# A change to a kernel

A Trainium2 kernel in raw Bass. Each change is traced through the code before it is run; then its result is given, and at the end why.

## The reference

~~~python
import numpy as np
import jax
import jax.numpy as jnp
def _softmax(x, axis=-1):
    return jax.nn.softmax(x, axis=axis)
def _gelu(x):
    return jax.nn.gelu(x, approximate=True)
def _silu(x):
    return jax.nn.silu(x)
def _sigmoid(x):
    return jax.nn.sigmoid(x)
def _layernorm(x, axis=-1, eps=1e-05):
    m = jnp.mean(x, axis=axis, keepdims=True)
    v = jnp.var(x, axis=axis, keepdims=True)
    return (x - m) / jnp.sqrt(v + eps)
def _scatter_add(tgt, idx, src, axis=0):
    return tgt.at[idx].add(src)
def _segment_sum(src, seg, n):
    return jax.ops.segment_sum(src, seg, n)
kernel_name = 'mk_adj_resnorm_d1_adj_r2_49085e'
def setup_inputs(seed: int=0):
    np.random.seed(seed)
    _w = jnp.asarray
    def _rec_inputs():
        import jax
        import jax.numpy as jnp
        _gk = jax.random.key(seed)
        x = -0.0006008 + 1.001 * jax.random.normal(jax.random.fold_in(_gk, 1), (8192, 128), jnp.float32)
        _a = jax.random.bernoulli(jax.random.fold_in(_gk, 2), 0.000976562, (8192, 8192))
        _a = jnp.logical_or(_a, jnp.eye(8192, dtype=bool))
        _af = _a.astype(jnp.float32)
        _af = _af * jax.random.uniform(jax.random.fold_in(_gk, 3), (8192, 8192), jnp.float32, 0.05, 1)
        adj = _af
        return (x, adj)
    x, adj = _rec_inputs()
    def _L0_gnn_setup():
        import jax, jax.numpy as jnp
        import numpy as np
        N = 5000
        F = 128
        key = jax.random.key(seed)
        k1, k2 = jax.random.split(key)
        x = jax.random.normal(k1, (N, F), dtype=jnp.float32)
        A = jax.random.uniform(k2, (N, N), dtype=jnp.float32)
        W = jnp.ones((F,), dtype=jnp.float32)
        return {'input': x, 'A': A, 'W': W}
    _L0_gnn_all = _L0_gnn_setup()
    _L0_gnn_in = {k: v for k, v in _L0_gnn_all.items() if k in ('W',)}
    del _L0_gnn_all
    return {'x': x, 'adj': adj, 'L0_gnn_W': _L0_gnn_in['W']}
def reference(x, adj, L0_gnn_W):
    import jax
    import jax.numpy as jnp
    def _L0_gnn_ref(input, A, W):
        import jax, jax.numpy as jnp
        import numpy as np
        N = 5000
        F = 128
        hidden = input * W
        return A @ hidden
    x = _layernorm(x + _L0_gnn_ref(x, adj, L0_gnn_W), axis=-1)
    return x
_drawn_inputs = setup_inputs
def setup_inputs(seed=0):
    import zlib
    import numpy as np
    out = dict(_drawn_inputs(seed))
    spreads = {'L0_gnn_W': (1.0, 0.2)}
    factors = {}
    for name, (base, spread) in spreads.items():
        noise = np.random.default_rng([zlib.crc32(name.encode()), seed]).standard_normal(out[name].shape)
        drawn = base * np.exp(spread * noise) if base else spread * noise
        out[name] = jnp.asarray(drawn.astype(out[name].dtype))
    for name, factor in factors.items():
        out[name] = (out[name] * factor).astype(out[name].dtype)
    return out
~~~

## The kernel

This version passes the check below.

~~~python
from contextlib import ExitStack
import concourse.bass as bass
from concourse import mybir
F32 = mybir.dt.float32
F32R = mybir.dt.float32r
U16 = mybir.dt.uint16
ALU = mybir.AluOpType
ACT = mybir.ActivationFunctionType
P = 128
ROWS = 512
CHUNKS = 4
EPS = 1e-5
LINE = 2048
RAW = 8
HI = 3
LO = 3
XRING = 4
RESID = 2
BANKS = 7
FIRST = 6
FINE = 4
HALVED = 28
LAG = 3
APART = 10
WARM = (7, 3)
LAST = 3
ON_PE = 2
WEIGH_AFTER = 3
PLANES_AFTER = 4
TURN_AFTER = 4
DMA_TURN_AFTER = 5 + RAW
SOONER = 8
JOIN_AFTER = 14
STATS_AFTER = 15
ROOT_AFTER = 17
NORM_AFTER = 18
STORE_AFTER = 28
def tile_at(t, tpg):
    if t < FIRST * tpg:
        return t % FIRST, t // FIRST
    return t // tpg, t % tpg
def resnorm_program(nc, x, head, adj, w, ident, xT, out):
    _, TPG, F = x.shape
    F //= CHUNKS
    TILES = FINE + adj.shape[0]
    GROUPS = TILES // TPG
    BLOCKS = ROWS // P
    assert F == P and GROUPS == TPG and CHUNKS * F == ROWS
    assert FINE <= min(FIRST, RAW) and (FINE + HALVED) % RAW == 0 and FIRST < BANKS
    PACED = FINE + HALVED
    assert LAG < CHUNKS
    def last_tile(g):
        return FIRST * (TPG - 1) + g if g < FIRST else (g + 1) * TPG - 1
    def epilogue_from(g):
        if g == 0:
            return last_tile(FIRST - 1)
        return max(last_tile(g), epilogue_from(g - 1) + APART)
    def by_dma(g):
        return g < GROUPS - ON_PE
    def epilogue_of(t, after):
        return [g for g in range(GROUPS - 1) if epilogue_from(g) + after == t]
    def turned_of(t, after):
        return [g for g in range(GROUPS - 1)
                if epilogue_from(g) + after - (0 if by_dma(g) else SOONER) == t]
    def parts(n):
        return [slice(i * CHUNKS // n, (i + 1) * CHUNKS // n) for i in range(n)]
    def pieces(t):
        return parts(CHUNKS if t < FINE else 2 if t < PACED else 1)
    def high_pieces(t):
        return parts(CHUNKS if t < PACED else 1)
    def made(t, i=None):
        done = sum(len(pieces(u)) for u in range(min(t, PACED))) + max(t - FINE - HALVED, 0)
        return done + (len(pieces(t)) if i is None else i + 1)
    def high_made(t, chunks):
        done = sum(len(high_pieces(u)) for u in range(min(t, PACED))) + max(t - FINE - HALVED, 0)
        return done + (chunks.stop if t < PACED else 1)
    def turn_of(g, b0=0):
        return g - (GROUPS - ON_PE) + (2 if b0 else 1)
    WHOLE = [(g, 0, BLOCKS) for g in range(GROUPS - 1)]
    HALVES = [(GROUPS - 1, 0, BLOCKS // 2), (GROUPS - 1, BLOCKS // 2, BLOCKS)]
    def unit(g, b0):
        return g + (1 if b0 else 0)
    def last_bank(h):
        return (GROUPS + h) % BANKS
    with ExitStack() as ctx:
        def sb(name, shape, dt=F32, align=LINE):
            return ctx.enter_context(nc.sbuf_tensor(name, shape, dt, align_bytes=align))
        def sem(name):
            return ctx.enter_context(nc.semaphore(name))
        x_sb = sb("x_sb", [P, XRING, CHUNKS * F])
        x_hi = sb("x_hi", [P, TPG, CHUNKS * F], F32R)
        x_lo = sb("x_lo", [P, TPG, CHUNKS * F], F32R)
        raw = sb("raw", [P, RAW, CHUNKS, ROWS])
        a_hi = sb("a_hi", [P, HI, CHUNKS, ROWS], F32R)
        a_lo = sb("a_lo", [P, LO, CHUNKS, ROWS], F32R)
        yT = sb("yT", [P, ROWS])
        planes = sb("planes", [P, 2, ROWS], U16)
        turned_planes = sb("turned_planes", [P, 2 * BLOCKS, F], U16)
        z = sb("z", [P, BLOCKS * F])
        x_res = sb("x_res", [P, RESID, ROWS])
        o_sb = sb("o_sb", [P, BLOCKS, F])
        ident_sb = sb("ident_sb", [P, P])
        w_sb = sb("w_sb", [P, 1], align=32)
        stats = sb("stats", [P, BLOCKS, 6], align=32)
        moments = sb("moments", [P, BLOCKS, 2], align=32)
        neg_half = sb("neg_half", [P, BLOCKS], align=32)
        root = sb("root", [P, BLOCKS], align=32)
        rstd0 = sb("rstd0", [P, BLOCKS], align=32)
        newton = sb("newton", [P, BLOCKS], align=32)
        rstd = sb("rstd", [P, BLOCKS], align=32)
        neg_mean = sb("neg_mean", [P, 1], align=32)
        centred = sb("centred", [P, F])
        eps = sb("eps", [P, 1], align=32)
        sums = ctx.enter_context(nc.psum_tensor("sums", [P, BANKS, ROWS], F32))
        turned = ctx.enter_context(nc.psum_tensor("turned", [P, BLOCKS * F], F32))
        def last_turned(b):
            return turned if b < BLOCKS // 2 else sums[:, last_bank(b)]
        def z_of(g, b):
            return (z if by_dma(g) else turned if g < GROUPS - 1 else last_turned(b))[:, b * F:(b + 1) * F]
        def halves_of(words):
            return words[:, :].bitcast(U16).rearrange("p (r h) -> p h r", h=2)
        consts_loaded = sem("consts_loaded")
        x_loaded = [sem(f"x_loaded{i}") for i in range(XRING)]
        res_loaded = [sem(f"res_loaded{i}") for i in range(RESID)]
        first_loaded = [[sem(f"first_loaded{t}_{c}") for c in range(CHUNKS)] for t in range(FINE)]
        half_loaded = [[sem(f"half_loaded{s}_{h}") for h in range(2)] for s in range(RAW)]
        tile_loaded = [sem(f"tile_loaded{s}") for s in range(RAW)]
        first_x_loaded = sem("first_x_loaded")
        zeros_made = sem("zeros_made")
        x_hi_made = sem("x_hi_made")
        x_lo_made = sem("x_lo_made")
        hi_made = sem("hi_made")
        lo_made = sem("lo_made")
        tile_used = sem("tile_used")
        weighed = sem("weighed")
        planes_made = sem("planes_made")
        planes_turned = sem("planes_turned")
        z_made = sem("z_made")
        sums_turned = sem("sums_turned")
        early_turned = sem("early_turned")
        hi_used = sem("hi_used")
        neg_mean_made = sem("neg_mean_made")
        centred_made = sem("centred_made")
        last_row_made = sem("last_row_made")
        eps_made = sem("eps_made")
        half_summed = sem("half_summed")
        half_joined = sem("half_joined")
        stats_made = sem("stats_made")
        moments_made = sem("moments_made")
        neg_half_made = sem("neg_half_made")
        root_made = sem("root_made")
        rstd0_made = sem("rstd0_made")
        newton_made = sem("newton_made")
        rstd_made = sem("rstd_made")
        rows_made = sem("rows_made")
        rows_stored = sem("rows_stored")
        CONSTS = 2 * 16
        def piece_landed(t, i):
            if t < FINE:
                return first_loaded[t][i], 16
            if t < PACED:
                return half_loaded[t % RAW][i], 16 * (t // RAW + (0 if t % RAW < FINE else 1))
            return tile_loaded[t % RAW], 16 * ((t - FINE - HALVED) // RAW + 1)
        def hi_of(t, chunks):
            if t < TILES - 2:
                return a_hi[:, t % HI, chunks]
            return (x_lo if t == TILES - 1 else x_hi)[:, 0:CHUNKS][:, chunks]
        def lo_of(t, chunks):
            if t < TILES - 1:
                return a_lo[:, t % LO, chunks]
            return x_lo[:, CHUNKS:2 * CHUNKS][:, chunks]
        block = ctx.enter_context(nc.Block())
        @block.sync
        def _(sp):
            def load_x(k):
                if k >= XRING:
                    sp.wait_ge(x_lo_made, k - XRING + 1)
                fs = slice(F if k == 0 else 0, CHUNKS * F)
                sp.dma_start(x_sb[:, k % XRING, fs], x[:, k, fs]).then_inc(x_loaded[k % XRING], 16)
            def load(t):
                if t >= RAW:
                    sp.wait_ge(lo_made, made(t - RAW))
                for i, cs in enumerate(pieces(t)):
                    landed, _ = piece_landed(t, i)
                    if t >= FINE:
                        sp.dma_start(raw[:, t % RAW, cs], adj[t - FINE, :, cs]).then_inc(landed, 16)
                    elif (t, i) != (0, 0):
                        sp.dma_start(raw[:, t, i], head[t, i]).then_inc(landed, 16)
            def load_residual(g):
                if g >= RESID:
                    sp.wait_ge(weighed, g - RESID + 1)
                sp.dma_start(x_res[:, g % RESID], xT[g]).then_inc(res_loaded[g % RESID], 16)
            def store(g, b0, b1):
                sp.wait_ge(rows_made, g * BLOCKS + b1)
                sp.dma_start(out[g, :, b0:b1], o_sb[:, b0:b1]).then_inc(rows_stored, 16)
            def turn(g):
                sp.wait_ge(planes_made, g + 1)
                if g:
                    sp.wait_ge(z_made, g)
                sp.dma_start_transpose(turned_planes[:, :, :], planes[:, :, :]).then_inc(planes_turned, 16)
            sp.dma_start(x_sb[:, 0, 0:F], x[:, 0, 0:F]).then_inc(first_x_loaded, 16)
            for t in range(TILES):
                g, k = tile_at(t, TPG)
                if t == 0:
                    load_x(0)
                elif (t + 2) % FIRST == 0 and t + 2 < FIRST * TPG:
                    load_x((t + 2) // FIRST)
                load(t)
                if t == 8 * FIRST:
                    sp.dma_start(w_sb[:, :], w).then_inc(consts_loaded, 16)
                    sp.dma_start(ident_sb[:, :], ident).then_inc(consts_loaded, 16)
                for soon in epilogue_of(t, 0):
                    load_residual(soon)
                if t == TILES - 2 * LAST:
                    load_residual(GROUPS - 1)
                for done in epilogue_of(t, DMA_TURN_AFTER):
                    if by_dma(done):
                        turn(done)
                for done in turned_of(t, STORE_AFTER):
                    store(*WHOLE[done])
            for done in range(GROUPS - 1):
                if done not in [g for t in range(TILES) for g in turned_of(t, STORE_AFTER)]:
                    store(*WHOLE[done])
            store(*HALVES[0])
            store(GROUPS - 1, BLOCKS // 2, BLOCKS - 1)
            sp.wait_ge(rows_stored, 16 * (GROUPS + 2))
        @block.scalar
        def _(act):
            LAST_BLOCK = BLOCKS - 1
            def split_x(k):
                fs = slice(F if k == 0 else 0, CHUNKS * F)
                act.wait_ge(x_loaded[k % XRING], 16 * (k // XRING + 1))
                act.activation(x_hi[:, k, fs], x_sb[:, k % XRING, fs], ACT.Copy).then_inc(x_hi_made, 1)
            def split_tile(t):
                if t >= TILES - 2:
                    act.wait_ge(tile_used, (GROUPS - 1) * TPG + 2 * CHUNKS)
                elif t >= HI:
                    act.wait_ge(lo_made, made(t - HI))
                    act.wait_ge(hi_used, t - HI + 1)
                for i, cs in enumerate(high_pieces(t)):
                    landed, count = piece_landed(t, i * len(pieces(t)) // len(high_pieces(t)))
                    act.wait_ge(landed, count)
                    act.activation(hi_of(t, cs), raw[:, t % RAW, cs], ACT.Copy).then_inc(hi_made, 1)
                    if (t, i) == (0, 0):
                        split_x(0)
            def split_planes(g):
                act.wait_ge(weighed, g + 1)
                if g:
                    act.wait_ge(planes_turned, 16 * g)
                act.activation(planes[:, :, :], halves_of(yT), ACT.Copy).then_inc(planes_made, 1)
            def join_planes(g):
                act.wait_ge(planes_turned, 16 * (g + 1))
                if g:
                    act.wait_ge(rows_made, BLOCKS * g)
                act.activation(halves_of(z), turned_planes[:, :, :], ACT.Copy).then_inc(z_made, 1)
            def take_root(g, b0, b1):
                act.wait_ge(moments_made, g * BLOCKS + b1)
                if g and b0 == 0:
                    act.wait_ge(rstd_made, g)
                act.activation(root[:, b0:b1], moments[:, b0:b1, 1], ACT.Sqrt, bias=eps[:, 0:1])\
                   .then_inc(root_made, 1)
            def last_row():
                g, b = GROUPS - 1, LAST_BLOCK
                act.wait_ge(neg_mean_made, 1)
                act.activation(centred[:, :], z_of(g, b), ACT.Identity, bias=neg_mean[:, 0:1]).then_inc(centred_made, 1)
                act.wait_ge(centred_made, 1)
                act.wait_ge(rstd_made, GROUPS + 1)
                act.wait_ge(rows_stored, 16 * g)
                act.activation(o_sb[:, b], centred[:, :], ACT.Copy, scale=rstd[:, b:b + 1]).then_inc(last_row_made, 1)
                act.wait_ge(last_row_made, 1)
                act.dma_start(out[g, :, b:b + 1], o_sb[:, b:b + 1]).then_inc(rows_stored, 16)
            act.dma_start(raw[:, 0, 0], head[0, 0]).then_inc(first_loaded[0][0], 16)
            act.activation(root[0:1, 0:1], nc.const_aps.tensor(1.0, (1, 1), F32), ACT.Sqrt)
            act.wait_ge(eps_made, 1)
            act.wait_ge(first_x_loaded, 16)
            act.activation(x_hi[:, 0, 0:F], x_sb[:, 0, 0:F], ACT.Copy).then_inc(x_hi_made, 1)
            for t in range(TILES):
                g, k = tile_at(t, TPG)
                split_tile(t)
                if (t + 2) % FIRST == 0 and t + 2 < FIRST * TPG:
                    split_x((t + 2) // FIRST)
                for done in epilogue_of(t, PLANES_AFTER):
                    if by_dma(done):
                        split_planes(done)
                for done in turned_of(t, JOIN_AFTER):
                    if by_dma(done):
                        join_planes(done)
                for done in turned_of(t, ROOT_AFTER):
                    take_root(*WHOLE[done])
            for half in HALVES:
                take_root(*half)
            last_row()
        @block.gpsimd
        def _(pool):
            for k in range(TPG):
                pool.wait_ge(x_hi_made, k + 2)
                if k == TPG - 1:
                    pool.wait_ge(tile_used, 1)
                pool.tensor_tensor(x_lo[:, k], x_sb[:, k % XRING], x_hi[:, k].bitcast(F32), ALU.subtract).then_inc(x_lo_made, 1)
        @block.vector
        def _(vec):
            def split_tile(t):
                if LO <= t < TILES - 1:
                    vec.wait_ge(tile_used, t - LO + 1)
                for i, cs in enumerate(pieces(t)):
                    vec.wait_ge(hi_made, high_made(t, cs))
                    vec.tensor_tensor(lo_of(t, cs), raw[:, t % RAW, cs],
                                      hi_of(t, cs).bitcast(F32), ALU.subtract).then_inc(lo_made, 1)
            def weigh(g):
                vec.wait_ge(tile_used, last_tile(g) + 1 if g < GROUPS - 1 else TILES - LAST)
                vec.wait_ge(res_loaded[g % RESID], 16 * (g // RESID + 1))
                if g == 0:
                    vec.wait_ge(consts_loaded, CONSTS)
                elif by_dma(g - 1):
                    vec.wait_ge(planes_made, g)
                else:
                    vec.wait_ge(sums_turned, turn_of(g - 1))
                vec.scalar_tensor_tensor(out=yT[:, :], in0=sums[:, g % BANKS], scalar=w_sb[:, 0:1],
                                         in1=x_res[:, g % RESID], op0=ALU.mult, op1=ALU.add)\
                   .then_inc(weighed, 1)
            def join(g, b0, b1):
                h = unit(0, b0)
                vec.wait_ge(half_summed, h + 1)
                vec.wait_ge(weighed, GROUPS)
                vec.scalar_tensor_tensor(out=yT[:, b0 * P:b1 * P], in0=sums[:, last_bank(h), b0 * P:b1 * P],
                                         scalar=w_sb[:, 0:1], in1=yT[:, b0 * P:b1 * P],
                                         op0=ALU.mult, op1=ALU.add).then_inc(half_joined, 1)
            def statistics(g, b0, b1):
                for b in range(b0, b1):
                    vec.bn_stats(stats[:, b], z_of(g, b)).then_inc(stats_made, 1)
            def variance(g, b0, b1):
                for b in range(b0, b1):
                    vec.wait_ge(stats_made, g * BLOCKS + b + 1)
                    vec.bn_aggr(moments[:, b], stats[:, b]).then_inc(moments_made, 1)
                vec.wait_ge(moments_made, g * BLOCKS + b1)
                vec.tensor_scalar(neg_half[:, b0:b1], moments[:, b0:b1, 1], -0.5, -0.5 * EPS,
                                  ALU.mult, ALU.add).then_inc(neg_half_made, 1)
            def mean_of_last():
                vec.tensor_scalar(neg_mean[:, :], moments[:, BLOCKS - 1, 0:1], -1.0, None, ALU.mult)\
                   .then_inc(neg_mean_made, 1)
            def refine(g, b0, b1):
                u = unit(g, b0)
                vec.wait_ge(root_made, u + 1)
                vec.reciprocal(rstd0[:, b0:b1], root[:, b0:b1]).then_inc(rstd0_made, 1)
                vec.wait_ge(rstd0_made, u + 1)
                vec.wait_ge(neg_half_made, u + 1)
                vec.tensor_tensor(newton[:, b0:b1], neg_half[:, b0:b1], rstd0[:, b0:b1], ALU.mult)\
                   .then_inc(newton_made, 1)
                vec.wait_ge(newton_made, 2 * u + 1)
                vec.tensor_tensor(newton[:, b0:b1], newton[:, b0:b1], rstd0[:, b0:b1], ALU.mult)\
                   .then_inc(newton_made, 1)
                vec.wait_ge(newton_made, 2 * u + 2)
                vec.scalar_tensor_tensor(out=rstd[:, b0:b1], in0=newton[:, b0:b1], scalar=1.5,
                                         in1=rstd0[:, b0:b1], op0=ALU.add, op1=ALU.mult)\
                   .then_inc(rstd_made, 1)
            def rows(g, b0, b1):
                vec.wait_ge(rstd_made, unit(g, b0) + 1)
                if g:
                    vec.wait_ge(rows_stored, 16 * g)
                for b in range(b0, b1):
                    vec.tensor_scalar(o_sb[:, b], z_of(g, b), moments[:, b, 0:1], rstd[:, b:b + 1],
                                      ALU.subtract, ALU.mult).then_inc(rows_made, 1)
            vec.memset(x_lo[:, TPG - 1].bitcast(F32), 0.0).then_inc(zeros_made, 1)
            vec.memset(eps[:, :], EPS).then_inc(eps_made, 1)
            for t in range(TILES):
                split_tile(t)
                for done in epilogue_of(t, WEIGH_AFTER):
                    weigh(done)
                for done in turned_of(t, STATS_AFTER):
                    if by_dma(done):
                        vec.wait_ge(z_made, done + 1)
                    else:
                        vec.wait_ge(sums_turned, turn_of(done))
                    statistics(done, 0, BLOCKS // 2)
                for done in turned_of(t, STATS_AFTER + 1):
                    statistics(done, BLOCKS // 2, BLOCKS)
                    variance(*WHOLE[done])
                for done in turned_of(t, NORM_AFTER):
                    refine(*WHOLE[done])
                for done in turned_of(t, NORM_AFTER + 1):
                    rows(*WHOLE[done])
            first, second = HALVES
            weigh(GROUPS - 1)
            join(*first)
            vec.wait_ge(sums_turned, turn_of(*first[:2]))
            statistics(*first)
            variance(*first)
            refine(*first)
            rows(*first)
            join(*second)
            vec.wait_ge(early_turned, 1)
            statistics(GROUPS - 1, BLOCKS // 2, BLOCKS - 1)
            vec.wait_ge(sums_turned, turn_of(*second[:2]))
            statistics(GROUPS - 1, BLOCKS - 1, BLOCKS)
            variance(*second)
            mean_of_last()
            refine(*second)
            rows(GROUPS - 1, BLOCKS // 2, BLOCKS - 1)
        @block.tensor
        def _(pe):
            def zeros(n):
                for _ in range(n):
                    pe.matmul(sums[:, BANKS - 1], x_lo[:, TPG - 1, 0:P], x_lo[:, TPG - 1], start=True, stop=True)
            def high_chunk(t, c):
                g, k = tile_at(t, TPG)
                if t % FIRST == 0 and c < 2:
                    pe.wait_ge(x_hi_made, c + 1 if t == 0 else k + 2)
                pe.wait_ge(hi_made, high_made(t, slice(c, c + 1)))
                pe.matmul(sums[:, g % BANKS], x_hi[:, k, c * F:(c + 1) * F], hi_of(t, c),
                          start=(k == 0 and c == 0), stop=False)
            def rest_chunk(t, c):
                g, k = tile_at(t, TPG)
                if g == 0 and c == 0:
                    pe.wait_ge(x_lo_made, k + 1)
                mm = pe.matmul(sums[:, g % BANKS], x_lo[:, k, c * F:(c + 1) * F], hi_of(t, c),
                               start=False, stop=False)
                if c == CHUNKS - 1:
                    mm.then_inc(hi_used, 1)
            def low_chunk(t, c):
                g, k = tile_at(t, TPG)
                pe.wait_ge(lo_made, made(t, c * len(pieces(t)) // CHUNKS))
                mm = pe.matmul(sums[:, g % BANKS], x_hi[:, k, c * F:(c + 1) * F], lo_of(t, c),
                               start=False, stop=False)
                if c == CHUNKS - 1:
                    mm.then_inc(tile_used, 1)
            def first_products():
                zeros(WARM[0])
                high_chunk(0, 0)
                low_chunk(0, 0)
                zeros(WARM[1])
                high_chunk(0, 1)
                rest_chunk(0, 0)
                rest_chunk(0, 1)
                for c in range(2, CHUNKS):
                    high_chunk(0, c)
                    rest_chunk(0, c)
            def paced_products(t):
                for c in range(CHUNKS):
                    high_chunk(t, c)
                    rest_chunk(t, c)
                    behind = t * CHUNKS + c - LAG
                    low_chunk(behind // CHUNKS, behind % CHUNKS)
            def products(t):
                g, k = tile_at(t, TPG)
                bank = g % BANKS
                final = last_tile(g) if g < GROUPS - 1 else TILES - LAST - 1
                if g == 0:
                    pe.wait_ge(x_hi_made, k + 2)
                if k == 0 and g >= BANKS:
                    pe.wait_ge(weighed, g - BANKS + 1)
                pe.wait_ge(hi_made, high_made(t, slice(0, CHUNKS)))
                for c in range(CHUNKS):
                    pe.matmul(sums[:, bank], x_hi[:, k, c * F:(c + 1) * F], hi_of(t, c),
                              start=(k == 0 and c == 0), stop=False)
                for c in range(CHUNKS):
                    rest_chunk(t, c)
                pe.wait_ge(lo_made, made(t))
                for c in range(CHUNKS):
                    mm = pe.matmul(sums[:, bank], x_hi[:, k, c * F:(c + 1) * F], lo_of(t, c),
                                   start=False, stop=(t == final and c == CHUNKS - 1))
                mm.then_inc(tile_used, 1)
            def last_products(t, b0, b1, between=None):
                _, k = tile_at(t, TPG)
                rows = slice(b0 * P, b1 * P)
                bank = last_bank(unit(0, b0))
                pe.wait_ge(hi_made, high_made(t, slice(0, CHUNKS)))
                for c in range(CHUNKS):
                    pe.matmul(sums[:, bank, rows], x_hi[:, k, c * F:(c + 1) * F], hi_of(t, c)[:, rows],
                              start=(t == TILES - LAST and c == 0), stop=False)
                for c in range(CHUNKS):
                    pe.matmul(sums[:, bank, rows], x_lo[:, k, c * F:(c + 1) * F], hi_of(t, c)[:, rows],
                              start=False, stop=False)
                if between:
                    turn(*between)
                pe.wait_ge(lo_made, made(t))
                for c in range(CHUNKS):
                    mm = pe.matmul(sums[:, bank, rows], x_hi[:, k, c * F:(c + 1) * F], lo_of(t, c)[:, rows],
                                   start=False, stop=(t == TILES - 1 and c == CHUNKS - 1))
                return mm
            def turn(g, b0, b1):
                if g < GROUPS - 1:
                    pe.wait_ge(weighed, g + 1)
                else:
                    pe.wait_ge(half_joined, unit(0, b0) + 1)
                if g == GROUPS - ON_PE:
                    pe.wait_ge(consts_loaded, CONSTS)
                elif b0 == 0:
                    pe.wait_ge(rows_made, g * BLOCKS)
                for b in range(b0, b1):
                    mm = pe.transpose(z_of(g, b), yT[:, b * P:(b + 1) * P], ident_sb[:, :])
                    if g == GROUPS - 1 and b0 and b < b1 - 1:
                        mm.then_inc(early_turned, 1)
                mm.then_inc(sums_turned, 1)
            pe.wait_ge(zeros_made, 1)
            first_products()
            for t in range(1, PACED):
                paced_products(t)
            for c in range(CHUNKS - LAG, CHUNKS):
                low_chunk(PACED - 1, c)
            for t in range(PACED, TILES - LAST):
                products(t)
                for done in epilogue_of(t, TURN_AFTER):
                    if not by_dma(done):
                        turn(*WHOLE[done])
            first, second = HALVES
            for t in range(TILES - LAST, TILES):
                mm = last_products(t, *first[1:])
            mm.then_inc(half_summed, 1)
            for t in range(TILES - LAST, TILES):
                mm = last_products(t, *second[1:], between=first if t == TILES - LAST else None)
            mm.then_inc(half_summed, 1)
            turn(*second)
def kernel(x, adj, L0_gnn_W):
    import numpy as np
    import concourse.bacc as bacc
    from concourse.bass_utils import run_bass_kernel_spmd
    n, f = x.shape
    groups, chunks = n // ROWS, n // P
    tiles = chunks // CHUNKS
    adj_t = np.asarray(adj).reshape(groups, ROWS, tiles, CHUNKS, P).transpose(0, 2, 4, 3, 1)
    order = [tile_at(t, tiles) for t in range(groups * tiles)]
    arrays = {
        "x_l": np.ascontiguousarray(np.asarray(x).reshape(chunks, P, f).transpose(1, 0, 2))
               .reshape(P, tiles, CHUNKS * f),
        "head_l": np.stack([adj_t[g, k].transpose(1, 0, 2) for g, k in order[:FINE]]),
        "adj_l": np.stack([adj_t[g, k] for g, k in order[FINE:]]),
        "w_l": np.asarray(L0_gnn_W).reshape(f, 1),
        "ident_l": np.eye(P, dtype=np.float32),
        "xT_l": np.ascontiguousarray(np.asarray(x).reshape(groups, ROWS, f).transpose(0, 2, 1)),
    }
    nc = bacc.Bacc("TRN2", target_bir_lowering=False, num_devices=1)
    aps = [nc.dram_tensor(name, a.shape, F32, kind="ExternalInput").ap() for name, a in arrays.items()]
    out = nc.dram_tensor("out_l", [groups, P, ROWS // P, f], F32, kind="ExternalOutput").ap()
    resnorm_program(nc, *aps, out)
    r = run_bass_kernel_spmd(nc, [arrays], core_ids=[0])
    return r.results[0]["out_l"].transpose(0, 2, 1, 3).reshape(n, f)
~~~

## The check

Each version is built for the chip and then run in the instruction-level simulator with its race detector on. The run must end, and the outputs must be finite and agree with the reference within bounds. A version can fail by a data race, a semaphore race, a deadlock, NaN or inf, wrong values, a read of memory that it has not written, or a refusal by the build. The simulator fills memory that was never written with NaN and refuses most reads of bytes that still belong to an earlier tile.

## Change 1, to the kernel above

~~~diff
--- before.py
+++ after.py
@@ -17,11 +17,11 @@
 XRING = 4
 RESID = 2
 BANKS = 7
-FIRST = 6
+FIRST = 4
 FINE = 4
 HALVED = 28
 LAG = 3
-APART = 10
+APART = 12
 WARM = (7, 3)
 LAST = 3
 ON_PE = 2
@@ -31,10 +31,12 @@
 DMA_TURN_AFTER = 5 + RAW
 SOONER = 8
 JOIN_AFTER = 14
-STATS_AFTER = 15
-ROOT_AFTER = 17
-NORM_AFTER = 18
-STORE_AFTER = 28
+STATS_AFTER = 16
+VARIANCE_AFTER = 18
+ROOT_AFTER = 19
+NORM_AFTER = 20
+ROWS_AFTER = 21
+STORE_AFTER = 31
 def tile_at(t, tpg):
     if t < FIRST * tpg:
         return t % FIRST, t // FIRST
@@ -374,11 +376,14 @@
                     statistics(done, 0, BLOCKS // 2)
                 for done in turned_of(t, STATS_AFTER + 1):
                     statistics(done, BLOCKS // 2, BLOCKS)
+                for done in turned_of(t, VARIANCE_AFTER):
                     variance(*WHOLE[done])
                 for done in turned_of(t, NORM_AFTER):
                     refine(*WHOLE[done])
-                for done in turned_of(t, NORM_AFTER + 1):
-                    rows(*WHOLE[done])
+                for done in turned_of(t, ROWS_AFTER):
+                    rows(done, 0, BLOCKS // 2)
+                for done in turned_of(t, ROWS_AFTER + 1):
+                    rows(done, BLOCKS // 2, BLOCKS)
             first, second = HALVES
             weigh(GROUPS - 1)
             join(*first)
~~~

### Trace

1. The diff, hunk by hunk.
   - `FIRST` 6→4: changes `tile_at`, the `load_x`/`split_x` cadence, `last_tile`, the constants load at `t == 8 * FIRST`, and which `sums` banks fill early.
   - `APART` 10→12: spaces the epilogues.
   - `STATS_AFTER` 16, new `VARIANCE_AFTER` 18, `ROOT_AFTER` 19, `NORM_AFTER` 20, new `ROWS_AFTER` 21, `STORE_AFTER` 31: move work on `stats`, `moments`, `root`, `rstd` and `o_sb`.
   - Vector loop: `variance` gets its own slot, and `rows(*WHOLE[done])` becomes `rows(done, 0, BLOCKS // 2)` then `rows(done, BLOCKS // 2, BLOCKS)`. Touched: `o_sb`, `rstd_made`, `rows_stored`, `rows_made`.

2. Sizes. n = 8192 gives GROUPS = 16, TPG = 16, TILES = 4 + 252 = 256 and BLOCKS = 4. The asserts: `FINE <= min(FIRST, RAW)` is 4 <= 4, 32 % 8 == 0, and 4 < 7. All hold. No buffer shape depends on `FIRST`, so space is unchanged.

3. Tile order. For t < 64, (g, k) = (t % 4, t // 4); at t = 64 the order goes to (4, 0). The last tiles of groups 0..3 are 60..63, that of group 4 is 79. The host builds `order` with the same `tile_at`, so the data agree. PACED = 32 tiles, so the paced products touch only groups 0..3 with k up to 7.

4. Does x arrive in time at the faster cadence? `(t + 2) % FIRST == 0` fires at t = 2, 6, ..., 58 for k = 1..15, and tile 4k first needs k. At t = 14 `load_x(4)` waits `x_lo_made` >= 1, which pool gives once `x_hi_made` is 2. At t = 58 `load_x(15)` waits for 12, that is x_lo of k = 11, whose x_hi is made by ACT at t = 42. SP lags nothing it must itself supply. On the PE, `high_chunk` waits at t % 4 == 0 for k + 2, and `products` waits k + 2 when g == 0; `rest_chunk` waits `x_lo_made` k + 1 at g == 0. Each k starts with g == 0, so every x read is covered.

5. The zeros in `x_lo[:, 15]`: pool overwrites them after `tile_used` >= 1, which comes from `low_chunk(0, 3)` in `paced_products(1)` at c = 2, behind all the `zeros`. The first real use is tile 60, after `x_lo_made` 16. The PE page of the Trainium skill says matmuls start and complete in program order, so the increment follows the zero products.

6. PSUM banks. `zeros` write bank 6, taken by group 6 at t = 96 on the same engine. Epilogue starts: e(0) = 63, e(1) = 75, 87, 99, 111, 123, 135, 147, 159, 171, 183, 195, 207, then e(13) = 223 and e(14) = 239. Group 7 reuses bank 0 at t = 112 after `weighed` >= 1, from vector slot 66. Group 15 at t = 240 needs `weighed` 9, from slot 162. The last banks are 2 and 3, earlier held by groups 9 and 10; `turn(14)` on the PE at t = 243 waits `weighed` >= 15 first. No bank is reused early.

7. Constants load at t = 32 instead of 48. The first reader, `weigh(0)` at slot 66, waits `consts_loaded` CONSTS. Reads of w and ident are ordered.

8. Moved epilogue slots for group 0: weigh 66, planes 67, DMA turn 76, join 77, statistics 79 and 80, variance 81, root 82 (ACT), refine 83, rows 84 and 85, store 94. `take_root(0)` waits `moments_made` >= 4, supplied at vector slot 81. `refine(0)` waits `root_made` >= 1, then increments `rstd_made` once, to 1. That much runs.

9. Is split `rows` correct in its waits? The function begins `vec.wait_ge(rstd_made, unit(g, b0) + 1)`, with `def unit(g, b0): return g + (1 if b0 else 0)`. First half, slot 84: unit(0, 0) + 1 = 1, satisfied; `rows_made` goes to 2. Second half, slot 85: b0 = 2, so unit(0, 2) + 1 = 2. The wait asks for `rstd_made` >= 2.

10. Who can bring `rstd_made` to 2? The only increment is in `refine`, on the vector queue. `refine(*WHOLE[0])` has given its one. The next is `refine(*WHOLE[1])` at slot e(1) + 20 = 95, behind the blocked wait on the same in-order queue. The +1 of `unit` was meant for the last group, whose halves are refined separately; WHOLE groups are refined once. The vector engine therefore waits for an increment that only it can make later.

11. Does anything else release it? No other engine touches `rstd_made`. Downstream, `lo_made` stops after tile 85, so the PE stops in `products(86)` at `wait_ge(lo_made, made(86))`; ACT stops at `split_tile(89)` on `lo_made` made(86), and SP stops at `load(94)` on made(86). `join_planes(1)` at ACT slot 89 would also want `rows_made` >= 4, while only 2 were made. Everything stops.

12. Remaining places, in brief. `join(g)` waits `rows_made` 4g at e(g) + 14, with rows of g - 1 ending at least 4 slots earlier; `rows(g)` wants the store issued at e(g - 1) + 31 and sits at e(g - 1) + 33 or later. `variance` of the next group overwrites `moments` only after `z_made`, itself behind `rows_made`. These would be ordered, were the second half of rows reachable.

13. Weighing. The retiming and `FIRST` = 4 show no uncovered access before slot 85. The wait in step 9 fails on every schedule at the first group, because its count needs a later instruction of the same queue. The forecast is a deadlock of the vector engine, met before any output is stored.

Verdict before the run: it deadlocks (chance of passing: 2 in 100).

### Result

The version deadlocked.

~~~text
DeadlockException: Deadlock detected!
simulate(): machine quiescent with 42 timeline(s) still parked — deadlock:
  core 0 I-1324: parked on SemWait { wait: SyncWait { sync_type: semaphore, id: 152, ant_name: Some("lo_made"), wait_mode: sem_ge_imm, wait_value: Some(127), wait_reg: None }, receive_overhead_ns: 4 }
  core 0 I-2528: parked on SemWait { wait: SyncWait { sync_type: semaphore, id: 173, ant_name: Some("rstd_made"), wait_mode: sem_ge_imm, wait_value: Some(2), wait_reg: None }, receive_overhead_ns: 7 }
  core 0 I-312: parked on SemWait { wait: SyncWait { sync_type: semaphore, id: 152, ant_name: Some("lo_made"), wait_mode: sem_ge_imm, wait_value: Some(127), wait_reg: None }, receive_overhead_ns: 0 }
  core 0 I-5053: parked on SemWait { wait: SyncWait { sync_type: semaphore, id: 152, ant_name: Some("lo_made"), wait_mode: sem_ge_imm, wait_value: Some(127), wait_reg: None }, receive_overhead_ns: 29 }
[cut]
~~~

## Trying a fix

Step 9 found it: I-2528, parked on `rstd_made` >= 2, is the second-half `rows(0, 2, 4)`, and the three waits on `lo_made` >= 127 follow. A whole group is refined once, so both halves need g + 1; only the last group needs `unit`.

~~~diff
--- before.py
+++ after.py
@@ -357,5 +357,5 @@
                    .then_inc(rstd_made, 1)
             def rows(g, b0, b1):
-                vec.wait_ge(rstd_made, unit(g, b0) + 1)
+                vec.wait_ge(rstd_made, (unit(g, b0) if g == GROUPS - 1 else g) + 1)
                 if g:
                     vec.wait_ge(rows_stored, 16 * g)
~~~

Both halves of groups 0 to 14 now wait for g + 1, given by their own `refine`; group 15 keeps 16 and 17. `rows_made` still gains 4 for each of groups 0 to 14. The tightest hidden place is `rows(14)` at slot 253, needing store 13 from SP slot 254, whose load asks only for tile 246's `lo_made`. That cycle does not close. The remaining risk lies in the retimed slots never yet reached. Chance of passing: 94 in 100.

The patched version passed the check.

In the simulator alone, not on a chip, the pass confirms that `refine` gives each whole group the single count its two `rows` halves need. The patch cures the fault and gives up neither overlap nor any part of the change. The forecast's "`rows(14)` at slot 253" is false: 239 - 8 + 21 is 252, and only its second half is at 253. Store 13 at 254 still closes no cycle.

## Why change 1 failed

A wait on a count that only a later instruction of the same in-order queue can supply never ends. The rule comes from the code and the message. A chip would hang too: the Trainium skill's page on debugging hangs lists unsatisfiable semaphore waits as a cause. Before the change whole groups called `rows` with `b0` 0 only; a nonzero `b0` came only with the last group, refined once per half.

The trace in hindsight. Steps 9 and 10 decided it, and step 11's `made(86)` recounts to the 127 in the message: 16 + 56 + 54 is 126 through tile 85. Step 11's "No other engine touches `rstd_made`" is too broad: `take_root` and `last_row` on the scalar engine wait on it, but only `refine` increments it. Step 4's "for k + 2" does not hold for the first chunk of tile 0, where `high_chunk` waits for `c + 1`, that is 1, which covers the piece of x it reads.

Step 12 is false in two places. "sits at e(g - 1) + 33 or later" fails for group 14: its slots come `SOONER` by 8, so `rows(14)` starts at e(13) + 29, before the store of group 13. It is still no cycle, as `load(254)` needs only `made(246)`.

"only after `z_made`" fails for groups 14 and 15, which go through `sums_turned`. `turn` waits for `rows_made` only for group 15. For group 14 it waits for `weighed` and `consts_loaded`, and there `variance(14)`, slot 249, waits for the `stats_made` of its own `bn_stats`, slots 247 and 248, which come on the vector queue after `rows(13)`, slots 244 and 245.

The pass of the patched version settles, in the simulator, the doubts over `FIRST` = 4, the bank reuse and the moved slots.

To carry over. When a call that runs once per group is split into halves, recompute every wait count that depends on the half's start against how many increments the producer really gives. A helper such as `unit` may count halves only where the producer is split as well.
